# A change to a kernel

A Trainium2 kernel in raw Bass for eight cores. Each change is traced through the code before it is run; then its result is given, and at the end why.

## The inputs

From the reference program:

~~~python
kernel_name = 'mk_recurrent_d2_jaxref_r8_6f845b'
~~~

The reference program's inputs, by name, type and shape, before any split over the cores:

~~~text
L0_attn_x: float32 [4, 512, 256]
L0_attn_Wq: float32 [256, 256]
L0_attn_Wk: float32 [256, 256]
L0_attn_Wv: float32 [256, 256]
L0_attn_Wo: float32 [256, 256]
L0_attn_bo: float32 [256]
L0_ffn_gate_W_packed: int32 [2048, 128]
L0_ffn_gate_scales: float32 [2048, 8]
L0_ffn_up_W_packed: int32 [2048, 128]
L0_ffn_up_scales: float32 [2048, 8]
L0_ffn_down_W_packed: int32 [256, 1024]
L0_ffn_down_scales: float32 [256, 64]
L1_attn_w_q: float32 [256, 2048]
L1_attn_b_q: float32 [2048]
L1_attn_w_k: float32 [256, 2048]
L1_attn_b_k: float32 [2048]
L1_attn_w_v: float32 [256, 2048]
L1_attn_b_v: float32 [2048]
L1_attn_w_o: float32 [2048, 256]
L1_attn_b_o: float32 [256]
L1_ffn_gate_w: float32 [16, 256]
L1_ffn_expert_bias: float32 [16]
L1_ffn_w1: float32 [16, 256, 176]
L1_ffn_w2: float32 [16, 176, 256]
L1_ffn_w3: float32 [16, 256, 176]
L1_ffn_sw1: float32 [256, 352]
L1_ffn_sw2: float32 [352, 256]
L1_ffn_sw3: float32 [256, 352]
~~~

## The kernel

This version passes the check below. Parts that the changes do not touch are left out, as marked.

~~~python
from contextlib import ExitStack
import concourse.bass as bass
import numpy as np
from concourse import mybir
F32 = mybir.dt.float32
F16 = mybir.dt.float16
BF16 = mybir.dt.bfloat16
I32 = mybir.dt.int32
U16 = mybir.dt.uint16
U8 = mybir.dt.uint8
FP8 = mybir.dt.float8e3
ALU = mybir.AluOpType
ACT = mybir.ActivationFunctionType
AX = mybir.AxisListType
P = 128
B, T, D = 4, 512, 256
CORES = 8
SHARERS = CORES // B
NT = T // P
OWN = T // SHARERS
NO = OWN // P
DC = D // P
H0, HD0 = 16, 16
# ... lines 24 to 35 left out
STACK = 3 * HD0
ROWS = STACK + 2
SHIFT = 64.0
SHIFT_PAIR = float(np.full(2, SHIFT, np.float16).view(np.float32)[0])
VCOL, VLO, VPAD = 2 * HD0 + 1, HD0 + 1, 2 * HD0 + 2
KEYPLACE = {0: (0, 0, 0), 1: (1, 0, T), 3: (1, 3 * P, T + 3 * P), 2: (2, 0, 2 * T)}
PTW = 2 * T + 2 * P
ROWPLACE = {3: (0, 0), 2: (1, 0), 0: (1, 3 * P), 1: (2, 0)}
# ... lines 44 to 46 left out
    first = t // SHARERS * SHARERS * P + t % SHARERS
# ... lines 48 to 50 left out
        self.sem, self.n = sem, 0
# ... lines 52 to 56 left out
def split_product(pe, out, lhs, rhs, start, stop):
    mm = None
    n = len(lhs)
    for c in range(n):
        for i, (a, b) in enumerate(((0, 0), (0, 1), (1, 0))):
            mm = pe.matmul(out, lhs[c][a], rhs[c][b], start=start and c == 0 and i == 0,
                           stop=stop and c == n - 1 and i == 2, skip_group_check=True)
    return mm
# ... lines 65 to 68 left out
class LayerNorm:
    def __init__(self, nc, ctx, tag, x, xT, ident, eps_tile, banks, interleaved, xn, parts):
        sb = lambda n, s, d: ctx.enter_context(nc.sbuf_tensor(f"{n}_{tag}", s, d))
        sem = lambda n: ctx.enter_context(nc.semaphore(f"{n}_{tag}"))
        self.x, self.ident, self.banks, self.interleaved, self.xn, self.parts = x, ident, banks, interleaved, xn, parts
# ... lines 74 to 149 left out
        sb = lambda name, shape, dt, c=ctx: c.enter_context(nc.sbuf_tensor("s_" + name, shape, dt))
        stored = ctx.enter_context(nc.semaphore("output_stored"))
        x = sb("x", [P, NT, D], F32)
        xT = sb("xT", [P, 2, DC, T], F16)
        ident, ident_b = sb("ident", [P, P], F16), sb("ident_b", [P, P], BF16)
        zeros = sb("zeros", [P, P], F16)
        eps_tile = sb("eps", [P, 1], F32)
        mine = sb("mine", [P, SHARERS], F32)
        bqkv = [sb(f"b{n}1", [P, H1], F32) for n in "qkv"]
        psum = [ctx.enter_context(nc.psum_tensor(f"bank{i}", [P, 512], F32)) for i in range(8)]
# ... lines 160 to 171 left out
STAGE = 1024
HALF0 = MLP // 2
CODE_SCALE = 2.0 ** 14
GROUPS, SPREAD = 8, P // 8
LOADS = 2
class Fp4Buffers:
    def __init__(self, nc, ctx):
        sb = lambda n, s, d: ctx.enter_context(nc.sbuf_tensor("fp4_" + n, s, d))
        self.codes = [sb(f"codes{m}", [P, MLP], I32) for m in range(3)]
        self.scales = [[sb(f"scale_{n}{m}", [P, MLP], dt) for m in range(3)] for n, dt in (("hi", BF16), ("lo", F16))]
        self.packed = sb("packed", [P, 2, HALF0], U16)
        self.code, self.sign = sb("code", [P, 2, HALF0], U16), sb("sign", [P, 2, HALF0], U16)
        self.each = sb("each", [P, 3, P], F32)
        self.each_hi, self.each_lo = sb("each_hi", [P, 3, P], BF16), sb("each_lo", [P, 3, P], F16)
def layer0(nc, A, x, xT, mine, ident, ident_b, zeros, eps_tile, fp4, wqk1, wv1, bqkv, psum):
    SC = HD0 ** -0.5
    with ExitStack() as c:
        sb = lambda n, s, d, cc=c: cc.enter_context(nc.sbuf_tensor("b0_" + n, s, d))
        sem = lambda n: c.enter_context(nc.semaphore("b0_" + n))
# ... lines 191 to 193 left out
        wqkv = sb("wqkv", [P, 2, DC, 3 * D], F16)
# ... lines 195 to 199 left out
        qs, ks = sb("qs", [P, H0 // 2, T], F16), sb("ks", [P, H0 // 2, T], F16)
        vs = sb("vs", [P, NT, H0, VPAD], F16)
        nm = sb("nm", [P, 4, 2, 2, NT], F32)
        nmp = sb("nmp", [P, 4, 2, 2, 2, NT], F16)
        nmT = sb("nmT", [32, 4, P], F16)
        ex = sb("ex", [P, 2, PTW], F32)
        pT = sb("pT", [P, 2, 2, PTW], F16)
        g4 = sb("g4", [P, 4, T], F32)
        gsq, ga, gt, gb = (g4[:, i, :] for i in range(4))
# ... lines 209 to 220 stand in the diff
        early.close()
        o = sb("o", [P, NT, D], F32)
        orec, osum = sb("orec", [P, NT, 2], F32), sb("osum", [P, NT, 2, HD0], F32)
        oparts = sb("oparts", [P, 2, NT, P], F16)
        oT = sb("oT", [P, DC, 2, T], F16)
        flat = pT[:, :, :, :].rearrange("p a b w -> p (a b w)")
# ... lines 227 to 237 stand in the diff
        codes_loaded = [sem(f"codes_loaded{u}") for u in range(LOADS)]
        scales_loaded = [sem(f"scales_loaded{u}") for u in range(LOADS)]
# ... lines 240 to 247 stand in the diff
            sem(n) for n in ("st_mm", "exp_done", "p_hi", "p_lo", "av_mm", "o_read", "o_done"))
        o_lo, ot_mm, ot_done, wo_mm = (sem(n) for n in ("o_lo", "ot_mm", "ot_done", "wo_mm"))
        g_mm, u_mm, sq_r, ga_r, gt_r, gb_r, gp_r, h_hi, h_lo, d_mm = (
            sem(n) for n in ("g_mm", "u_mm", "sq", "ga", "gt", "gb", "gp", "h_hi", "h_lo", "d_mm"))
# ... lines 252 to 258 stand in the diff
        def piece_parts(i):
            w, m = pieces[i]
            cols = slice(0, STAGE)
            return (wqk1[:, m, 0, cols], wqk1[:, m, 1, cols]) if w == "wqk" else (wv1[:, 0, m, cols], wv1[:, 1, m, cols])
# ... lines 263 to 269 left out
        def w_target(u, nib):
            m, half = UNITS[u]
            cols = slice(half * HALF0, (half + 1) * HALF0)
            if m < 2:
                return wffn[m][:, 0, nib, cols], wffn[m][:, 1, nib, cols]
# ... lines 275 to 280 stand in the diff
        def hidden_lo(eng, s):
            eng.wait_ge(gp_r, s + 1)
            eng.wait_ge(h_hi, s + 1)
            eng.tensor_tensor(hT[:, s % 2, 1, :], gp[:, :], hT[:, s % 2, 0, :], ALU.subtract).then_inc(h_lo, 1)
# ... lines 285 to 288 left out
        def probs_hi(eng, h):
            eng.wait_ge(exp_done, 3 * h + 3)
            if h >= 2:
                eng.wait_ge(av_mm, h - 1)
            if h < P_HI_ON_ACT:
                ins = eng.activation(pT[:, h % 2, 0, :], ex[:, h % 2, :], ACT.Copy)
            else:
# ... lines 296 to 302 stand in the diff
        TURN_STEP = 14
        START_FILL = (14, 2, 7)
        NORM_FILL = 32
        with nc.Block() as block:
            @block.sync
            def _(sp):
# ... lines 309 to 311 left out
                def load_codes(u):
                    m, half = UNITS[u]
                    cols = slice(half * HALF0, (half + 1) * HALF0)
                    if u >= LOADS:
                        sp.wait_ge(codes_loaded[u % LOADS], 16 * (u // LOADS))
                    sp.dma_start(fp4.codes[m][:, cols], A[f"codes{m}"][:, cols]).then_inc(codes_loaded[u % LOADS], 16)
                def spread_scales(u):
                    m, half = UNITS[u]
                    cols = slice(half * HALF0, (half + 1) * HALF0)
                    if u >= LOADS:
                        sp.wait_ge(scales_loaded[u % LOADS], 32 * (u // LOADS))
# ... lines 323 to 346 stand in the diff
                        r = 64 * par + STACK
                        sp.dma_start(qs[r:r + 2, 2 * g:2 * g + 2, :].rearrange("a m (t q) -> a (m t) q", q=P),
                                     nmT[16 * par:16 * par + 16, g, :]).then_inc(nm_rows[g], 16)
# ... lines 350 to 372 stand in the diff
                maxima_in(1)
                maxima_in(2)
                sp.wait_ge(w_done, 4 * len(UNITS))
                sp.wait_ge(qkvo_lo, 4)
                for i, (w, m) in enumerate(pieces):
                    if i >= 2:
                        sp.wait_ge(a_lo[i % 2], i // 2)
                    sp.dma_start(stage[:, i % 2, :], A["wqk1" if w == "wqk" else "wv1"][
                        m * P:(m + 1) * P, 0:STAGE]).then_inc(a_loaded[i % 2], 16)
                    if i == 1:
                        maxima_in(3)
# ... lines 384 to 391 stand in the diff
                for m in (ident, ident_b, causal, causal_t, zeros):
                    pool.memset(m[:, :], 0.0).then_inc(made, 1)
                pool.wait_ge(made, 6)
                for m in (ident, ident_b):
                    pool.affine_select(out=m[:, :], in_=m[:, :], compare_op=ALU.not_equal, fill=1.0, base=0,
                                       pattern=[[-1, P]], channel_multiplier=1).then_inc(made, 1)
                for m, sign in ((causal[:, T - P:T], 1), (causal_t[:, :], -1)):
                    pool.affine_select(out=m, in_=m, compare_op=ALU.is_ge, fill=MASKED, base=0,
                                       pattern=[[-sign, P]], channel_multiplier=sign).then_inc(made, 1)
# ... lines 401 to 417 stand in the diff
                    h = s - 1
# ... lines 419 to 429 left out
            def _(pe):
                def fill(bank, n):
                    zeros4 = zeros[:, :].rearrange("p (a q) -> p a q", a=1).broadcast_to([P, NT, P])
                    for _ in range(n):
                        pe.matmul(bank[:, :].rearrange("p (a q) -> p a q", a=NT), zeros[:, :], zeros4, start=True, stop=True,
                                  skip_group_check=True)
# ... lines 436 to 448 stand in the diff
                            mm = pe.matmul(X[b][:, col:col + w], q[:, i * P:(i + 1) * P], k[:, 0:w], start=True,
                                           stop=True, skip_group_check=True)
                        mm.then_inc(m_mm, 1)
                def maxima_rows(g):
# ... lines 453 to 466 stand in the diff
                            col = KEYPLACE[kb][1]
                            w = T - kb * P
                            pe.matmul(X[b][:, col:col + w], ks[first:first + ROWS, row, kb * P:(kb + 1) * P],
                                      qs[first:first + ROWS, row, kb * P:T], start=n == 0, stop=False,
                                      skip_group_check=True)
                    for b in range(3):
                        for kb in BANKKEYS[b]:
                            col = KEYPLACE[kb][1]
                            mm = pe.matmul(X[b][:, col:col + P], ident_b[:, :], causal_t[:, :], start=False, stop=True,
                                           skip_group_check=True)
                        mm.then_inc(st_mm, 1)
                def weighted(h):
# ... lines 479 to 484 stand in the diff
                        pe.wait_ge(ot_done, 1)
                    for t in range(NT):
                        col = (t * 2 + h % 2) * VCOL
                        for kb in range(t + 1):
                            src = KEYPLACE[kb][2] + (t - kb) * P
                            for a, w in ((0, VCOL), (1, VLO)):
                                mm = pe.matmul(O[:, col:col + w], pT[:, h % 2, a, src:src + P], vs[:, kb, h, 0:w],
                                               start=kb == 0 and a == 0, stop=kb == t and a == 1, skip_group_check=True)
                    mm.then_inc(av_mm, 1)
                def hidden(m, s):
                    bank, done = ((GB, g_mm), (UB, u_mm))[m]
                    if s % 8 == 0:
# ... lines 497 to 502 stand in the diff
                def down(s, tiles):
                    if s % 8 == 0:
                        pe.wait_ge(w_done, 4 * ((s // 8) * 3 + 3))
                    pe.wait_ge(h_lo, s + 1)
                    for t in tiles:
                        mm = split_product(pe, FB[t // 2][:, (t % 2) * D:(t % 2 + 1) * D],
# ... lines 509 to 511 left out
                def output_turn(cc, pairs_read):
                    pe.wait_ge(o_lo, cc + 1)
                    pe.wait_ge(o_read, pairs_read)
                    for a in range(2):
                        for t in range(NT):
                            mm = pe.transpose(TURN[:, (a * NT + t) * P:(a * NT + t + 1) * P], oparts[:, a, t, :], ident[:, :])
                    mm.then_inc(ot_mm, 1)
                pe.wait_ge(made, 10)
                for j in range(2):
                    fill(FB[0], START_FILL[j])
                    ln.tensor(pe, j)
# ... lines 523 to 548 stand in the diff
                    late = h % 4 == 0 and f >= 0
                    if 0 <= h < H0 and not late:
# ... lines 551 to 553 left out
                    if s == H0 + 1:
# ... lines 555 to 562 stand in the diff
                        hidden(1, f)
# ... lines 564 to 600 left out
                    elif 0 <= f - 1 and s != TURN_STEP:
                        down(f - 1, range(NT))
            @block.scalar
# ... lines 604 to 610 stand in the diff
                def unit_pack(u):
                    m, half = UNITS[u]
                    act.wait_ge(codes_loaded[u % LOADS], 16 * (u // LOADS + 1))
                    if u >= 2:
                        act.wait_ge(code_ready, u - 1)
                    act.activation(fp4.packed[:, u % 2, :],
                                   fp4.codes[m][:, half * HALF0:(half + 1) * HALF0].bitcast(U8)[:, 0:4 * HALF0:4],
                                   ACT.Copy).then_inc(pack_done, 1)
# ... lines 619 to 625 left out
                act.activation(fp4.each[:, :, :], fp4.each[:, :, :], ACT.Copy, scale=CODE_SCALE).then_inc(each_split[0], 1)
                act.wait_ge(each_split[0], 1)
                act.activation(fp4.each_hi[:, :, :], fp4.each[:, :, :], ACT.Copy).then_inc(each_split[0], 1)
# ... lines 629 to 655 stand in the diff
                        if h >= 2:
                            act.wait_ge(p_lo, h - 1)
                        for b, (c0, c1) in enumerate(((0, T), (T, 2 * T), (2 * T, PTW))):
# ... lines 659 to 676 left out
                    for u in late_units(s - 1):
                        if u + 1 < len(UNITS):
                            unit_pack(u + 1)
                    for i in piece_steps(s):
# ... lines 681 to 686 stand in the diff
                            act.wait_ge(gb_r, f)
                        act.activation(gt, ga, ACT.Tanh, scale=GELU_K * GELU_C).then_inc(gt_r, 1)
# ... lines 689 to 702 left out
            def _(dve):
                done = Count(bits)
                def unit_bits(u):
                    byte = fp4.packed[:, u % 2, :]
                    dve.wait_ge(pack_done, u + 1)
                    if u:
                        dve.wait_ge(w_done, 4 * u)
                    for nib, (mask, up, sign, top) in enumerate(((0x07, 9, 0x08, 12), (0x70, 5, 0x80, 8))):
                        done(dve.tensor_scalar(fp4.code[:, nib, :], byte, mask, up, ALU.bitwise_and, ALU.logical_shift_left))
# ... lines 712 to 726 stand in the diff
                        dve.wait_ge(m_mm, 3 * h + b + 1)
                        for i in BANKROWS[b]:
                            col = ROWPLACE[i][1]
                            w = (i + 1) * P
                            ins = dve.tensor_tensor_reduce(out=masked[:, b * T + col:b * T + col + w], in0=X[b][:, col:col + w],
                                                           in1=causal[:, T - w:T], scale=-1.0, scalar=-MASKED,
                                                           op0=ALU.add, op1=ALU.min,
                                                           accum_out=nm[:, g, par, m, i:i + 1])
                        ins.then_inc(max_done, 1)
                    if h % 4 == 3:
                        flat = nm[:, g].rearrange("p r m t -> p r (m t)")
                        parts = nmp[:, g].rearrange("p r a m t -> p r a (m t)")
                        dve.wait_ge(max_done, 3 * h + 3)
                        done(dve.tensor_scalar(parts[:, :, 0, :], flat, 1.0 / SHIFT, None, ALU.mult))
                        done.wait(dve)
                        dve.scalar_tensor_tensor(out=parts[:, :, 1, :], in0=flat, scalar=1.0 / SHIFT, in1=parts[:, :, 0, :],
                                                 op0=ALU.mult, op1=ALU.subtract).then_inc(nmp_done, 1)
                o4 = O[:, 0:NT * 2 * VCOL].rearrange("p (t h e) -> p t h e", t=NT, e=VCOL)
                def output_begin(hp):
                    dve.wait_ge(av_mm, 2 * hp + 2)
# ... lines 747 to 754 stand in the diff
                    done.wait(dve)
                    dve.tensor_tensor(osum[:, :, :, :], osum[:, :, :, :], o4[:, :, :, VLO:VCOL], ALU.add).then_inc(o_read, 1)
# ... lines 757 to 760 left out
                def output_parts(cc):
# ... lines 762 to 764 left out
                    half = o[:, :, cc * P:(cc + 1) * P]
# ... lines 766 to 771 stand in the diff
                for j in range(2):
                    ln.vector_shift(dve, j)
                    ln.normalise(dve, j)
                ln.low(dve, 0)
# ... lines 776 to 795 stand in the diff
                        probs_hi(dve, h)
                    if s == H0 + 1:
                        output_begin(H0 // 2 - 1)
                    f = s - FLAG
                    if 0 <= f < NCH0:
# ... lines 801 to 803 left out
                        dve.scalar_tensor_tensor(out=ga, in0=gsq, scalar=1.0 / GELU_C, in1=GB[:, :],
                                                 op0=ALU.add, op1=ALU.mult).then_inc(ga_r, 1)
# ... lines 806 to 813 stand in the diff
                            dve.wait_ge(gp_r, f)
                        dve.scalar_tensor_tensor(out=gb, in0=gt, scalar=1.0, in1=GB[:, :],
                                                 op0=ALU.add, op1=ALU.mult).then_inc(gb_r, 1)
                        dve.wait_ge(u_mm, f + 1)
                        dve.wait_ge(gb_r, f + 1)
                        if f:
                            dve.wait_ge(h_lo, f)
                        dve.scalar_tensor_tensor(out=gp[:, :], in0=gb, scalar=0.5, in1=UB[:, :],
                                                 op0=ALU.mult, op1=ALU.mult).then_inc(gp_r, 1)
# ... lines 823 to 831 stand in the diff
                        output_parts(0)
                    if s == STEPS - 1:
# ... lines 834 to 843 stand in the diff
                def twice_silu(i):
# ... lines 845 to 872 left out
SHARE_ROWS = SHARE_LO + E + 1
# ... lines 874 to 879 left out
class Pieces:
    def __init__(self, nc, ctx, A, wqk, wv, wo, experts):
        sem = lambda n: ctx.enter_context(nc.semaphore(n))
        self.A, self.wqk, self.wv, self.wo, self.experts = A, wqk, wv, wo, experts
        self.stage = ctx.enter_context(nc.sbuf_tensor("s_stage_pieces", [P, 2, PIECE1], F32))
        self.loaded = [sem(f"piece_loaded{i}") for i in range(2)]
# ... lines 886 to 891 left out
        self.early = H1
# ... lines 893 to 895 left out
        kind, k = self.order[i][0:2]
        A, full = self.A, self.stage[:, i % 2, :]
        if kind in ("wqk", "wv"):
# ... lines 899 to 936 left out
    bank = psum[(0, 4)[m] + n % 2]
    for u, ch in enumerate(PAIRS[n]):
        mm = split_product(pe, bank[:, u * OWN:(u + 1) * OWN],
                           [[experts.w13[m][:, a, c2, ch * P:(ch + 1) * P] for a in range(2)] for c2 in range(DC)],
                           [[xo[:, a, c2, :] for a in range(2)] for c2 in range(DC)], True, True)
    return mm
def attention1(nc, A, xT, xo, mine, ident, ident_b, zeros, wqk, wv, wo, bqkv, experts, pieces, psum):
    SC = HD1 ** -0.5
    NI = H1
    KEYS = [BLOCK * (j + 1) for j in range(NO)]
    FILLS = (1, 0)
# ... lines 948 to 952 left out
    with ExitStack() as c:
        sb = lambda n, s, d: c.enter_context(nc.sbuf_tensor("a_" + n, s, d))
        sem = lambda n: c.enter_context(nc.semaphore("a_" + n))
# ... lines 956 to 965 left out
        idle = sb("idle", [P, 1], F32)
# ... lines 967 to 969 left out
        SB, TB, JB, AO, FB = psum[0:2], psum[2:4], psum[4:6], psum[6], psum[7]
# ... lines 971 to 973 left out
        LOGITS, TURN = AO[:, OWN:OWN + NO * E], AO[:, OWN:2 * OWN].bitcast(F16)
        LOGITS_STEP, SHARE_STEP = 2, 11
        wg32, wg = sb("wg32", [P, DC, E], F32), sb("wg", [P, 2, DC, E], F16)
        bias = sb("bias", [P, E], F32)
# ... lines 978 to 990 left out
        s_mm, biased, exp_done = sem("s_mm"), sem("bias_ready"), sem("exp_done")
# ... lines 992 to 995 left out
        made, mask_done = sem("made"), sem("mask_done")
# ... lines 997 to 1251 left out
                def maxima(n, f):
                    i = FILLS[f]
                    w = KEYS[i]
                    dve.wait_ge(s_mm, n * 2 + f + 1)
                    if n == 0:
                        dve.wait_ge(mask_done, 1)
                    if f == 0 and n >= 2:
                        dve.wait_ge(exp_done, n * 2 - 2)
                        dve.wait_ge(pn_lo, n - 1)
                    dve.tensor_tensor_reduce(out=ex[:, n % 2, PCOL[i]:PCOL[i] + w], in0=SB[f][:, 0:w],
                                             in1=unseen.rearrange("p a k -> p (a k)")[:, 2 * BLOCK - w:2 * BLOCK],
                                             scale=-SC, scalar=-MASKED, op0=ALU.add, op1=ALU.min,
                                             accum_out=nbias[:, n % 2, i:i + 1]).then_inc(biased, 1)
# ... lines 1265 to 1363 left out
        sb = lambda n, s, d: c.enter_context(nc.sbuf_tensor("m_" + n, s, d))
        sem = lambda n: c.enter_context(nc.semaphore("m_" + n))
# ... lines 1366 to 1369 left out
        GB, CB, UB, FB = psum[0:2], psum[2:4], psum[4:6], psum[6]
# ... lines 1371 to 1499 left out
        codes, scales = i[f"L0_ffn_{name}_W_packed"], i[f"L0_ffn_{name}_scales"]
# ... lines 1501 to 1549 left out
    for core in range(CORES):
        out[core // SHARERS, core % SHARERS::SHARERS] = r.results[core]["out_x"]
    return out
~~~

## The check

Each version is built for the chip and then run in the instruction-level simulator with its race detector on. The run must end, and the outputs must be finite and agree with the reference within bounds. A version can fail by a data race, a semaphore race, a deadlock, NaN or inf, wrong values, a read of memory that it has not written, or a refusal by the build. The simulator fills memory that was never written with NaN and refuses most reads of bytes that still belong to an earlier tile.

## Change 1, to the kernel above

~~~diff
--- before.py
+++ after.py
@@ -209,12 +209,14 @@
         et, eb = g4[:, 0:2, :], g4[:, 2:4, :]
         gp = sb("gp", [P, T], F32)
         idle = sb("idle", [P, 1], F32)
+        shift_rows = sb("shift_rows", [P, 2], F32)
         hT = sb("hT", [P, 2, 2, T], F16)
         early = ExitStack()
         qst = ex[:, :, :].rearrange("p a w -> p (a w)")[:, 0:DC * 3 * D].rearrange("p (c n) -> p c n", c=DC)
         ost = gp[:, :].rearrange("p (c n) -> p c n", c=DC)
         bost = stage[0:1, 0, 0:D]
         raw = sb("raw", [P, 2, 4, T], F16, early)
+        pick = sb("pick", [P, 2, 2, P // HD0, 4, HD0], F16, early)
         xn = hT[:, :, :, :].rearrange("p a b t -> p (a b t)").bitcast(F32).rearrange("p (j t d) -> p j t d", j=2, d=D)
         xn_parts = sb("xn_parts", [P, 2, 2, 2, DC, P], F16, early)
         ln = LayerNorm(nc, early, "ln0", x, xT, ident, eps_tile, psum[4:6], True, xn, xn_parts)
@@ -227,11 +229,13 @@
         xn1 = flat[:, 0:4 * T].bitcast(F32).rearrange("p (j t d) -> p j t d", j=2, d=D)
         parts1 = flat[:, 4 * T:8 * T].rearrange("p (j a t c q) -> p j a t c q", j=2, a=2, t=2, c=DC)
         ln1 = LayerNorm(nc, c, "ln1", x, xT, ident, eps_tile, psum[4:6], False, xn1, parts1)
-        scr = nc.dram_tensor("qk_stacks", [4, P // HD0, STACK, T], F16, kind="Internal").ap()
+        scr = nc.dram_tensor("qk_stacks", [2, P // HD0, STACK, T], F16, kind="Internal").ap()
         rows = [nc.dram_tensor(f"scale_rows_{n}", [3, GROUPS, MLP], dt, kind="Internal").ap()
                 for n, dt in (("hi", BF16), ("lo", F16))]
         X, O, GB, UB, FB = psum[0:3], psum[3], psum[4], psum[5], psum[6:8]
         TURN = O[:, :].bitcast(F16)
+        def nm_bank(g):
+            return TURN if g else FB[1][:, :].bitcast(F16)
         x_loaded = [sem(f"x_loaded{j}") for j in range(2)]
         qk_loaded, vo_loaded, biases, other, made = (
             sem(n) for n in ("qk_loaded", "vo_loaded", "biases_loaded", "other_loaded", "constants_made"))
@@ -240,8 +244,10 @@
         each_loaded, each_split, each_out = sem("each_loaded"), [sem(f"each_part{a}") for a in range(2)], sem("each_out")
         pack_done, bits, code_ready, w_done = sem("packed"), sem("bits"), sem("code_ready"), sem("w_done")
         qkvo_hi, qkvo_lo = sem("qkvo_hi"), sem("qkvo_lo")
-        qk_mm, raw_hi, raw_lo, v_mm, v_hi, v_lo = (sem(n) for n in ("qk_mm", "raw_hi", "raw_lo", "v_mm", "v_hi", "v_lo"))
-        spilled, stacked = [sem(f"spilled{i}") for i in range(4)], [sem(f"stacked{i}") for i in range(2)]
+        qkv_mm, qkv_hi, qkv_lo, picks_made, shift_made = (
+            sem(n) for n in ("qkv_mm", "qkv_hi", "qkv_lo", "picks_made", "shift_made"))
+        tile_mm, tile_on_dve, tile_on_act = (sem(n) for n in ("tile_mm", "tile_on_dve", "tile_on_act"))
+        spilled, stacked = [sem(f"spilled{i}") for i in range(2)], sem("stacked")
         m_mm, max_done, nmp_done, nm_mm, nmT_done = (sem(n) for n in ("m_mm", "max", "nm_parts", "nm_mm", "nmT"))
         nm_rows = [sem(f"nm_rows{g}") for g in range(4)]
         st_mm, exp_done, p_hi, p_lo, av_mm, o_read, o_done = (
@@ -252,7 +258,10 @@
         x_done = [sem(f"x_done{i}") for i in range(2)]
         e_t, e_q = (sem(n) for n in ("e_tanh", "e_q"))
         a_loaded, a_hi, a_lo = [sem(f"a_loaded{i}") for i in range(2)], sem("a_hi"), [sem(f"a_lo{i}") for i in range(2)]
-        CHUNK_ORDER = (0, 2, 1, 3)
+        O_, GB_, UB_, FB0_, FB1_ = psum[3:8]
+        QKV = [("chunk", 0, O_), ("chunk", 2, FB1_), ("chunk", 1, GB_), ("chunk", 3, UB_),
+               ("values", 0, FB0_), ("values", 1, O_)]
+        TILE_BANKS = (UB_, FB0_, O_, FB1_, GB_, UB_, FB0_, O_)
         UNITS = [(m, half) for half in range(2) for m in range(3)]
         pieces = [("wqk", m) for m in range(2 * DC)] + [("wv", m) for m in range(DC)]
         PIECES_FROM = 12
@@ -275,6 +284,17 @@
             v = wdown[:, :, :, :].rearrange("p a (j n) d -> p a n j d", n=2)
             j = slice(half * NCH0 // 4, (half + 1) * NCH0 // 4)
             return v[:, 0, nib, j, :], v[:, 1, nib, j, :]
+        def unit_weights(eng, u, nib):
+            m, half = UNITS[u]
+            cols = slice(half * HALF0, (half + 1) * HALF0)
+            eng.wait_ge(code_ready, u + 1)
+            eng.wait_ge(scales_loaded[u % LOADS], 32 * (u // LOADS + 1))
+            shaped = (lambda ap: ap) if m < 2 else (lambda ap: ap.rearrange("p (j d) -> p j d", d=D))
+            for a, target in enumerate(w_target(u, nib)):
+                eng.tensor_tensor(target, shaped(fp4.code[:, nib, :].bitcast(F16)), shaped(fp4.scales[a][m][:, cols]),
+                                  ALU.mult).then_inc(w_done, 1)
+        def maxima_heads(s):
+            return {0: (), 1: (4,), 2: (5, 6), 3: (7,)}.get(s, (s + LEAD,) if s + LEAD < H0 else ())
         def head_place(h):
             return h % 2 * 64, h // 2
         P_HI_ON_ACT = 12
@@ -296,7 +316,7 @@
                 ins = eng.tensor_copy(pT[:, h % 2, 0, :], ex[:, h % 2, :])
             ins.then_inc(p_hi, 1)
         def late_units(s):
-            return {0: [1], 1: [2], 4: [3], 6: [4], 8: [5]}.get(s, [])
+            return {1: [2], 4: [3], 6: [4], 8: [5]}.get(s, [])
         FLAG = 2
         LEAD = 4
         STEPS = NCH0 + FLAG + 1
@@ -323,24 +343,17 @@
                     for a in range(2):
                         src = rows[a][m][:, cols].rearrange("g (r n) -> g r n", r=1).broadcast_to([GROUPS, SPREAD, HALF0])
                         sp.dma_start(fp4.scales[a][m][:, cols], src).then_inc(scales_loaded[u % LOADS], 16)
-                def stack(half):
-                    for i in (2 * half, 2 * half + 1):
-                        ch = CHUNK_ORDER[i]
-                        sp.wait_ge(raw_hi, i + 1)
-                        for slot in ((0, 2), (0, 1))[ch // 2]:
-                            sp.dma_start(scr[ch][:, slot * HD0:(slot + 1) * HD0, :], raw[:, 0, ch, :]).then_inc(spilled[ch], 16)
-                        slot = (1, 2)[ch // 2]
-                        sp.wait_ge(raw_lo, i + 1)
-                        sp.dma_start(scr[ch][:, slot * HD0:(slot + 1) * HD0, :], raw[:, 1, ch, :]).then_inc(spilled[ch], 16)
-                    for i in (2 * half, 2 * half + 1):
-                        ch = CHUNK_ORDER[i]
-                        dst = (qs, ks)[ch // 2]
-                        sp.wait_ge(spilled[ch], 3 * 16)
-                        if half == 0 and ch // 2:
-                            sp.wait_ge(made, 13)
-                        for par in range(2):
-                            sp.dma_start(dst[64 * par:64 * par + STACK, half * 4:half * 4 + 4, :],
-                                         scr[ch].rearrange("(m par) r t -> par r m t", par=2)[par]).then_inc(stacked[half], 16)
+                def spill(i, a):
+                    sp.wait_ge((qkv_hi, qkv_lo)[a], 3 + i)
+                    for slot in (((0, 2), (0, 1))[i] if a == 0 else ((1,), (2,))[i]):
+                        sp.dma_start(scr[i][:, slot * HD0:(slot + 1) * HD0, :], raw[:, a, 2 * i + 1, :]).then_inc(spilled[i], 16)
+                def stack(i):
+                    sp.wait_ge(spilled[i], 3 * 16)
+                    if i:
+                        sp.wait_ge(made, 13)
+                    for par in range(2):
+                        sp.dma_start((qs, ks)[i][64 * par:64 * par + STACK, 4:8, :],
+                                     scr[i].rearrange("(m par) r t -> par r m t", par=2)[par]).then_inc(stacked, 16)
                 def maxima_in(g):
                     sp.wait_ge(nmT_done, g + 1)
                     for par in range(2):
@@ -350,23 +363,27 @@
                 sp.dma_start(fp4.each[:, :, :], A["scales"].rearrange("p (m n) -> p m n", m=3)).then_inc(each_loaded, 16)
                 w0 = A["wqkv0"].rearrange("(c p) n -> p c n", p=P)
                 sp.dma_start(qst[:, :, 0:2 * D], w0[:, :, 0:2 * D]).then_inc(qk_loaded, 16)
+                load_codes(0)
                 sp.dma_start(qst[:, :, 2 * D:3 * D], w0[:, :, 2 * D:3 * D]).then_inc(vo_loaded, 16)
-                sp.dma_start(ost, A["wo0"].rearrange("(c p) n -> p c n", p=P)).then_inc(vo_loaded, 16)
-                load_codes(0)
-                load_codes(1)
                 for a, part in enumerate((fp4.each_hi, fp4.each_lo)):
                     sp.wait_ge(each_split[a], 2 - a)
                     sp.dma_start(rows[a].rearrange("m g (s n) -> (g s) m n", n=P), part[:, :, :]).then_inc(each_out, 16)
                 sp.wait_ge(each_out, 32)
                 spread_scales(0)
+                sp.dma_start(ost, A["wo0"].rearrange("(c p) n -> p c n", p=P)).then_inc(other, 16)
                 sp.dma_start(mine[:, :], A["mine"]).then_inc(other, 16)
                 sp.dma_start(bost, A["bo0"]).then_inc(other, 16)
-                stack(0)
+                load_codes(1)
                 spread_scales(1)
                 load_codes(2)
+                for i in range(2):
+                    spill(i, 0)
+                maxima_in(0)
                 spread_scales(2)
-                stack(1)
-                maxima_in(0)
+                for i in range(2):
+                    spill(i, 1)
+                for i in range(2):
+                    stack(i)
                 for u in range(3, len(UNITS)):
                     load_codes(u)
                     spread_scales(u)
@@ -384,8 +401,7 @@
                 for dst, n in zip(bqkv, "qkv"):
                     sp.dma_start(dst[:, :], A[f"b{n}1"]).then_inc(biases, 16)
                 sp.wait_ge(biases, 3 * 16)
-                for half in range(2):
-                    sp.wait_ge(stacked[half], 4 * 16)
+                sp.wait_ge(stacked, 4 * 16)
             @block.gpsimd
             def _(pool):
                 pool.memset(eps_tile[:, :], EPS).then_inc(made, 1)
@@ -401,17 +417,24 @@
                 pool.memset(vs[:, :, :, HD0:VLO], 1.0).then_inc(made, 1)
                 for n, first in enumerate((32, 96)):
                     pool.wait_ge(made, 11 + n)
-                    pool.memset(ks[first:first + 32, :, :].bitcast(F32), SHIFT_PAIR).then_inc(made, 1)
+                    pool.memset(ks[first:first + 32, 4:8, :].bitcast(F32), SHIFT_PAIR).then_inc(made, 1)
                 pool.wait_ge(made, 13)
                 pool.memset(ones[:, :], 1.0).then_inc(made, 1)
+                pool.memset(pick[:, :, :, :, :, :], 0.0).then_inc(picks_made, 1)
+                pool.wait_ge(picks_made, 1)
+                by_head = ident[:, :].rearrange("p (h d) -> p h d", d=HD0)
+                for qk, a, slot in ((0, 0, 0), (0, 1, 1), (0, 0, 2), (1, 0, 0), (1, 0, 1), (1, 1, 2)):
+                    pool.tensor_copy(pick[:, qk, a, :, slot, :], by_head).then_inc(picks_made, 1)
                 pool.wait_ge(each_split[0], 2)
                 pool.tensor_tensor(fp4.each_lo[:, :, :], fp4.each[:, :, :], fp4.each_hi[:, :, :],
                                    ALU.subtract).then_inc(each_split[1], 1)
-                for i, (cols, loaded, count) in enumerate(((slice(0, 2 * D), qk_loaded, 16), (slice(2 * D, 3 * D), vo_loaded, 32))):
+                for i, (cols, loaded, count) in enumerate(((slice(0, 2 * D), qk_loaded, 16), (slice(2 * D, 3 * D), vo_loaded, 16))):
                     pool.wait_ge(loaded, count)
                     pool.wait_ge(qkvo_hi, i + 1)
                     pool.tensor_tensor(wqkv[:, 1, :, cols], qst[:, :, cols], wqkv[:, 0, :, cols],
                                        ALU.subtract).then_inc(qkvo_lo, 1)
+                for nib in range(2):
+                    unit_weights(pool, 0, nib)
                 pool.wait_ge(qkvo_hi, 3)
                 pool.tensor_tensor(wo[:, 1, :, :], ost, wo[:, 0, :, :], ALU.subtract).then_inc(qkvo_lo, 1)
                 for s in range(STEPS):
@@ -436,13 +459,17 @@
                 def maxima_scores(h):
                     first, row = head_place(h)
                     q, k = qs[first:first + STACK, row, :], ks[first:first + STACK, row, :]
-                    if h % 8 == 0:
-                        pe.wait_ge(stacked[h // 8], 4 * 16)
+                    if h < 8:
+                        pe.wait_ge(tile_on_dve, 1)
+                        pe.wait_ge(tile_on_act, 2 * (h // 2) + 1)
+                    elif h == 8:
+                        pe.wait_ge(stacked, 4 * 16)
+                    keys_behind = {4: 0, 5: 1, 6: 1}.get(h, h - LEAD - 1)
                     for b in range(3):
                         if h:
                             pe.wait_ge(max_done, 3 * (h - 1) + b + 1)
-                        if h > LEAD:
-                            pe.wait_ge(exp_done, 3 * (h - LEAD - 1) + b + 1)
+                        if keys_behind >= 0:
+                            pe.wait_ge(exp_done, 3 * keys_behind + b + 1)
                         for i in BANKROWS[b]:
                             col = ROWPLACE[i][1]
                             w = (i + 1) * P
@@ -453,14 +480,16 @@
                     pe.wait_ge(nmp_done, g + 1)
                     if g:
                         pe.wait_ge(o_read, 2 * g - 1)
-                    pe.transpose(TURN[0:32, 0:P], nmp[:, g].rearrange("p r a m t -> p (r a m t)"),
+                    else:
+                        pe.wait_ge(tile_on_act, 3)
+                    pe.transpose(nm_bank(g)[0:32, 0:P], nmp[:, g].rearrange("p r a m t -> p (r a m t)"),
                                  ident[:, :]).then_inc(nm_mm, 1)
                 def key_scores(h):
                     first, row = head_place(h)
                     if h % 4 == 0:
                         pe.wait_ge(nm_rows[h // 4], 32)
                     for b in range(3):
-                        pe.wait_ge(max_done, 3 * min(h + LEAD, H0 - 1) + b + 1)
+                        pe.wait_ge(max_done, 3 * (h + LEAD - 1 if h < 2 else min(h + LEAD, H0 - 1)) + b + 1)
                         if h + LEAD >= H0:
                             pe.wait_ge(exp_done, 3 * (h - 1) + b + 1)
                         for n, kb in enumerate(BANKKEYS[b]):
@@ -479,6 +508,8 @@
                     pe.wait_ge(p_lo, h + 1)
                     if h % 2 == 0 and h:
                         pe.wait_ge(o_read, h // 2)
+                    elif h == 0:
+                        pe.wait_ge(tile_on_act, 7)
                     if h % 4 in (0, 2):
                         pe.wait_ge(nmT_done, min((h + 2) // 4 + 1, 4))
                     if h + 2 == TURN_STEP:
@@ -497,6 +528,8 @@
                         pe.wait_ge(w_done, 4 * ((s // 8) * 3 + m + 1))
                     if s:
                         pe.wait_ge((gb_r, gp_r)[m], s)
+                    else:
+                        pe.wait_ge(tile_on_act, (4, 5)[m])
                     split_product(pe, bank[:, :],
                                   [[wffn[m][:, a, c2, s * P:(s + 1) * P] for a in range(2)] for c2 in range(DC)],
                                   [[xT[:, a, c2, :] for a in range(2)] for c2 in range(DC)], True, True).then_inc(done, 1)
@@ -523,26 +556,44 @@
                 fill(FB[0], START_FILL[2])
                 pe.wait_ge(qkvo_lo, 1)
                 ln.wait_copied(pe)
-                QB = (psum[0], psum[1], psum[2], psum[3])
-                for i, ch in enumerate(CHUNK_ORDER):
-                    col = (ch // 2) * D + (ch % 2) * P
-                    split_product(pe, QB[i][:, :],
-                                  [[wqkv[:, a, c2, col:col + P] for a in range(2)] for c2 in range(DC)],
-                                  [[xT[:, a, c2, :] for a in range(2)] for c2 in range(DC)], True, True).then_inc(qk_mm, 1)
-                pe.wait_ge(qkvo_lo, 2)
-                for t in range(NT):
-                    mm = split_product(pe, (GB, UB)[t // 2][:, (t % 2) * D:(t % 2 + 1) * D],
-                                       [[xT[:, a, c2, t * P:(t + 1) * P] for a in range(2)] for c2 in range(DC)],
-                                       [[wqkv[:, a, c2, 2 * D:3 * D] for a in range(2)] for c2 in range(DC)], True, True)
-                    if t % 2:
-                        mm.then_inc(v_mm, 1)
-                for f in range(2):
-                    pe.matmul(FB[f][:, :], zeros[:, :], xT[:, 0, 0, :], start=True, stop=False, skip_group_check=True)
-                pe.wait_ge(raw_lo, 4)
-                pe.wait_ge(v_lo, 2)
+                def projection(i):
+                    kind, n, bank = QKV[i]
+                    if i == 3:
+                        pe.wait_ge(tile_on_dve, 1)
+                    elif i > 3:
+                        pe.wait_ge(tile_on_act, i - 3)
+                    if kind == "values":
+                        for t in (2 * n, 2 * n + 1):
+                            mm = split_product(pe, bank[:, (t % 2) * D:(t % 2 + 1) * D],
+                                               [[xT[:, a, c2, t * P:(t + 1) * P] for a in range(2)] for c2 in range(DC)],
+                                               [[wqkv[:, a, c2, 2 * D:3 * D] for a in range(2)] for c2 in range(DC)], True, True)
+                    else:
+                        col = (n // 2) * D + (n % 2) * P
+                        mm = split_product(pe, bank[:, :],
+                                           [[wqkv[:, a, c2, col:col + P] for a in range(2)] for c2 in range(DC)],
+                                           [[xT[:, a, c2, :] for a in range(2)] for c2 in range(DC)], True, True)
+                    mm.then_inc(qkv_mm, 1)
+                def stack_tile(i):
+                    row, qk = i // 2, i % 2
+                    pe.wait_ge(qkv_lo, (1, 2, 2, 2, 3, 4, 5, 6)[i])
+                    for a in range(2):
+                        mm = pe.matmul(TILE_BANKS[i][:, :], pick[:, qk, a, 2 * row:2 * row + 2].rearrange("p h s d -> p (h s d)"),
+                                       raw[:, a, 2 * qk, :], start=a == 0, stop=a == 1, skip_group_check=True)
+                    mm.then_inc(tile_mm, 1)
+                for i in range(3):
+                    projection(i)
+                pe.wait_ge(picks_made, 7)
+                for i in range(4):
+                    stack_tile(i)
                 for h in range(LEAD):
                     maxima_scores(h)
+                    if h == 1:
+                        pe.wait_ge(qkvo_lo, 2)
+                    if h < 3:
+                        projection(3 + h)
                 maxima_rows(0)
+                for i in range(4, 8):
+                    stack_tile(i)
                 for s in range(STEPS):
                     h = s - 1
                     f = s - FLAG
@@ -555,8 +606,13 @@
                         weighted(h - 1)
                     if 0 <= h < H0 and late:
                         key_scores(h)
-                    if s + LEAD < H0:
-                        maxima_scores(s + LEAD)
+                    if s == 1:
+                        pe.wait_ge(tile_on_act, 6)
+                        pe.wait_ge(nmT_done, 1)
+                        for f2 in range(2):
+                            pe.matmul(FB[f2][:, :], zeros[:, :], xT[:, 0, 0, :], start=True, stop=False, skip_group_check=True)
+                    for m in maxima_heads(s):
+                        maxima_scores(m)
                     if s % 4 == 0 and 0 < s < H0:
                         maxima_rows(s // 4)
                     if 0 <= f < NCH0:
@@ -604,7 +660,7 @@
             def _(act):
                 def maxima_out(g):
                     act.wait_ge(nm_mm, g + 1)
-                    act.activation(nmT[:, g, :], TURN[0:32, 0:P], ACT.Copy).then_inc(nmT_done, 1)
+                    act.activation(nmT[:, g, :], nm_bank(g)[0:32, 0:P], ACT.Copy).then_inc(nmT_done, 1)
                 def piece_hi(i):
                     act.wait_ge(a_loaded[i % 2], 16 * (i // 2 + 1))
                     act.activation(piece_parts(i)[0], stage[:, i % 2, :], ACT.Copy).then_inc(a_hi, 1)
@@ -629,27 +685,44 @@
                 act.wait_ge(qk_loaded, 16)
                 act.activation(wqkv[:, 0, :, 0:2 * D], qst[:, :, 0:2 * D], ACT.Copy).then_inc(qkvo_hi, 1)
                 ln.copy_out(act, 0)
-                act.wait_ge(vo_loaded, 32)
+                unit_pack(0)
+                act.wait_ge(vo_loaded, 16)
                 act.activation(wqkv[:, 0, :, 2 * D:3 * D], qst[:, :, 2 * D:3 * D], ACT.Copy).then_inc(qkvo_hi, 1)
-                for i, ch in enumerate(CHUNK_ORDER):
-                    act.wait_ge(qk_mm, i + 1)
-                    act.activation(raw[:, 0, ch, :], psum[i][:, :], ACT.Copy,
-                                   scale=SC if ch < 2 else 1.0).then_inc(raw_hi, 1)
-                    if i == 2:
-                        unit_pack(0)
-                for i in range(2):
-                    act.wait_ge(v_mm, i + 1)
-                    act.activation(vs[:, 2 * i:2 * i + 2, :, 0:HD0],
-                                   (GB, UB)[i][:, :].rearrange("p (t h d) -> p t h d", t=2, d=HD0),
-                                   ACT.Copy).then_inc(v_hi, 1)
+                def projected_hi(i):
+                    kind, n, bank = QKV[i]
+                    act.wait_ge(qkv_mm, i + 1)
+                    if kind == "chunk":
+                        ins = act.activation(raw[:, 0, n, :], bank[:, :], ACT.Copy, scale=SC if n < 2 else 1.0)
+                    else:
+                        ins = act.activation(vs[:, 2 * n:2 * n + 2, :, 0:HD0],
+                                             bank[:, :].rearrange("p (t h d) -> p t h d", t=2, d=HD0), ACT.Copy)
+                    ins.then_inc(qkv_hi, 1)
+                def tile_out(i):
+                    row, qk = i // 2, i % 2
+                    act.wait_ge(tile_mm, i + 1)
+                    if qk:
+                        ins = act.activation(ks[:, row, :], TILE_BANKS[i][:, :], ACT.Identity, bias=shift_rows[:, 1:2])
+                    else:
+                        ins = act.activation(qs[:, row, :], TILE_BANKS[i][:, :], ACT.Copy)
+                    ins.then_inc(tile_on_act, 1)
+                for i in range(3):
+                    projected_hi(i)
+                act.wait_ge(shift_made, 2)
+                for i in range(1, 4):
+                    tile_out(i)
+                projected_hi(3)
                 unit_pack(1)
+                projected_hi(4)
+                act.wait_ge(other, 48)
                 act.activation(wo[:, 0, :, :], ost, ACT.Copy).then_inc(qkvo_hi, 1)
-                act.wait_ge(other, 32)
+                projected_hi(5)
                 act.activation(bo[:, 0, :], bost, ACT.Copy).then_inc(qkvo_hi, 1)
+                act.activation(idle[:, :], eps_tile[:, :], ACT.Exp)
+                maxima_out(0)
+                for i in range(4, 8):
+                    tile_out(i)
                 for k in range(SHARERS):
                     act.activation(own[:, k, :], ident[:, :], ACT.Copy, scale=mine[:, k:k + 1]).then_inc(qkvo_hi, 1)
-                act.activation(idle[:, :], eps_tile[:, :], ACT.Exp)
-                maxima_out(0)
                 for s in range(STEPS):
                     h = s - 1
                     if 0 <= h < H0:
@@ -681,6 +754,8 @@
                         piece_hi(i)
                     if 0 <= h < P_HI_ON_ACT:
                         probs_hi(act, h)
+                    if s == 1:
+                        unit_pack(2)
                     if 0 <= f < NCH0:
                         act.wait_ge(ga_r, f + 1)
                         if f:
@@ -712,15 +787,6 @@
                         done(dve.tensor_scalar(fp4.sign[:, nib, :], byte, sign, top, ALU.bitwise_and, ALU.logical_shift_left))
                     done.wait(dve)
                     dve.tensor_tensor(fp4.code[:, :, :], fp4.code[:, :, :], fp4.sign[:, :, :], ALU.bitwise_or).then_inc(code_ready, 1)
-                def unit_weights(u, nib):
-                    m, half = UNITS[u]
-                    cols = slice(half * HALF0, (half + 1) * HALF0)
-                    dve.wait_ge(code_ready, u + 1)
-                    dve.wait_ge(scales_loaded[u % LOADS], 32 * (u // LOADS + 1))
-                    shaped = (lambda ap: ap) if m < 2 else (lambda ap: ap.rearrange("p (j d) -> p j d", d=D))
-                    for a, target in enumerate(w_target(u, nib)):
-                        dve.tensor_tensor(target, shaped(fp4.code[:, nib, :].bitcast(F16)), shaped(fp4.scales[a][m][:, cols]),
-                                          ALU.mult).then_inc(w_done, 1)
                 def maxima(h):
                     g, par, m = h // 4, h % 2, h % 4 // 2
                     for b in range(3):
@@ -747,8 +813,8 @@
                     if hp:
                         dve.wait_ge(o_done, hp)
                     else:
-                        for ch in CHUNK_ORDER:
-                            dve.wait_ge(spilled[ch], 3 * 16)
+                        for i in range(2):
+                            dve.wait_ge(spilled[i], 3 * 16)
                     done(dve.reciprocal(orec[:, :, :], o4[:, :, :, HD0]))
                     done(dve.tensor_copy(osum[:, :, :, :], o4[:, :, :, 0:HD0]))
                 def output_end(hp):
@@ -766,6 +832,11 @@
                     done(dve.tensor_copy(oparts[:, 0], half))
                     done.wait(dve)
                     dve.tensor_tensor(oparts[:, 1], half, oparts[:, 0], ALU.subtract).then_inc(o_lo, 1)
+                dve.wait_ge(made, 8)
+                dve.tensor_reduce(out=shift_rows[:, 0:1], in_=ident[:, :].rearrange("p (b r) -> p b r", b=2)[:, :, STACK:P // 2],
+                                  op=ALU.add, axis=AX.XY).then_inc(shift_made, 1)
+                dve.wait_ge(shift_made, 1)
+                dve.tensor_scalar(shift_rows[:, 1:2], shift_rows[:, 0:1], SHIFT, None, ALU.mult).then_inc(shift_made, 1)
                 for j in range(2):
                     ln.vector_stats(dve, j, x_loaded[j], 16)
                     ln.vector_moments(dve, j)
@@ -776,20 +847,28 @@
                 ln.high(dve, 1)
                 ln.low(dve, 1)
                 ln.copy_out(dve, 1)
-                for i, ch in enumerate(CHUNK_ORDER):
-                    dve.wait_ge(raw_hi, i + 1)
-                    dve.scalar_tensor_tensor(out=raw[:, 1, ch, :], in0=psum[i][:, :], scalar=SC if ch < 2 else 1.0,
-                                             in1=raw[:, 0, ch, :], op0=ALU.mult, op1=ALU.subtract).then_inc(raw_lo, 1)
+                def projected_lo(i):
+                    kind, n, bank = QKV[i]
+                    dve.wait_ge(qkv_hi, i + 1)
+                    if kind == "chunk":
+                        ins = dve.scalar_tensor_tensor(out=raw[:, 1, n, :], in0=bank[:, :], scalar=SC if n < 2 else 1.0,
+                                                       in1=raw[:, 0, n, :], op0=ALU.mult, op1=ALU.subtract)
+                    else:
+                        tiles = slice(2 * n, 2 * n + 2)
+                        ins = dve.tensor_tensor(vs[:, tiles, :, VLO:VCOL],
+                                                bank[:, :].rearrange("p (t h d) -> p t h d", t=2, d=HD0),
+                                                vs[:, tiles, :, 0:HD0], ALU.subtract)
+                    ins.then_inc(qkv_lo, 1)
                 unit_bits(0)
                 for i in range(2):
-                    dve.wait_ge(v_hi, i + 1)
-                    dve.tensor_tensor(vs[:, 2 * i:2 * i + 2, :, VLO:VCOL],
-                                      (GB, UB)[i][:, :].rearrange("p (t h d) -> p t h d", t=2, d=HD0),
-                                      vs[:, 2 * i:2 * i + 2, :, 0:HD0], ALU.subtract).then_inc(v_lo, 1)
-                for nib in range(2):
-                    unit_weights(0, nib)
+                    projected_lo(i)
+                dve.wait_ge(tile_mm, 1)
+                dve.tensor_copy(qs[:, 0, :], TILE_BANKS[0][:, :]).then_inc(tile_on_dve, 1)
                 for h in range(LEAD):
                     maxima(h)
+                for i in range(2, 6):
+                    projected_lo(i)
+                unit_bits(1)
                 for s in range(STEPS):
                     h = s - 1
                     if P_HI_ON_ACT <= h < H0:
@@ -806,8 +885,11 @@
                     if s == H0 + 1:
                         output_end(H0 // 2 - 1)
                         output_parts(1)
-                    if s + LEAD < H0:
-                        maxima(s + LEAD)
+                    for m in maxima_heads(s):
+                        maxima(m)
+                    if s == 1:
+                        for nib in range(2):
+                            unit_weights(dve, 1, nib)
                     if 0 <= f < NCH0:
                         dve.wait_ge(gt_r, f + 1)
                         if f:
@@ -823,9 +905,9 @@
                     if 0 <= h - 1 < H0 - 1 and (h - 1) % 2:
                         output_begin((h - 1) // 2)
                         output_end((h - 1) // 2)
-                    if s == 1:
+                    if s == 3:
                         dve.wait_ge(qkvo_lo, 3)
-                        dve.wait_ge(other, 32)
+                        dve.wait_ge(other, 48)
                         dve.wait_ge(qkvo_hi, 4)
                         dve.tensor_tensor(bo[:, 1, :], bost, bo[:, 0, :], ALU.subtract).then_inc(qkvo_lo, 1)
                     if s == 10:
@@ -834,10 +916,10 @@
                         hidden_lo(dve, f - 1)
                         piece_lo(dve, len(pieces) - 1)
                     for u in late_units(s - 1):
-                        unit_weights(u, 1)
+                        unit_weights(dve, u, 1)
                     for u in late_units(s):
                         unit_bits(u)
-                        unit_weights(u, 0)
+                        unit_weights(dve, u, 0)
                     for i in piece_steps(s):
                         if i < len(pieces) - 1:
                             piece_lo(dve, i)
~~~

### Trace

1. Hunks in order.
- `shift_rows` and `pick` are new SBUF tensors; `pick` sits in `early`.
- `scr` shrinks to two chunks. `nm_bank(g)` picks FB[1] for g=0, else TURN.
- The qkv semaphores are renamed, and `QKV` and `TILE_BANKS` assign banks 3 to 7.
- `unit_weights(eng, ...)` and `maxima_heads` are new; `late_units` loses step 0.
- SP: `spill`/`stack`; `wo0` now counts on `other` (48); `load_codes` is reordered.
- Pool: `ks` memset on rows 4:8, pick copies, `vo_loaded` 16, unit 0 weights before the `wo` subtract.
- PE: new waits, `projection`, `stack_tile`, FB zeroing at s=1.
- ACT: `projected_hi`, `tile_out`, `unit_pack(2)` at s=1, `own` later.
- DVE: shift reduction, `projected_lo`, unit 1 weights at s=1, and the `bo` low part moved from s=1 to s=3.

2. Are the stacked rows right? `pick` column h*64+slot*16+d selects raw row h*16+d. For q, hi goes to slots 0 and 2 and lo to slot 1; for k, hi to 0 and 1 and lo to 2. The removed `stack` used the same slots. Slot 3 is zero. The reduction over `[STACK:P // 2]` gives 1 on partitions 48-63 and 112-127; times 64 it is the key bias, where the old memset left 64. Copying through a 0/1 matrix is exact for fp16.

3. Who writes these operands first? `made` reaches 8 after `ident_b`'s select, so DVE's wait covers `ident`. `picks_made` is 1+6=7, and PE waits for 7. `shift_made` is 2, which ACT awaits before the first tile. Pool reads `ident` after `made` 13. The bias is an SBUF [P,1] fp32 column, legal for ScalarE. The reduction writes fp32. Pool touches only SBUF.

4. PSUM banks. Projections 0, 1, 2 use banks 3, 7, 4. Tile 0 uses bank 5; tile 1 bank 6; tile 2 bank 3 after `qkv_lo` 2; tile 3 bank 7 after `qkv_lo` 2. Projection 3 rewrites bank 5 after `tile_on_dve` 1; projection 4 bank 6 after `tile_on_act` 1; projection 5 bank 3 after 2. The transpose takes bank 7 after `tile_on_act` 3. Tiles 4 to 7 wait for `qkv_lo` 3, 4, 5, 6, which free banks 4, 5, 6, 3. Later, hidden waits 4 and 5, the FB zeroing 6 with `nmT_done` 1, and `weighted(0)` waits 7. Each matches the tile read last from that bank.

5. Do the X banks collide under the new head schedule? The order is key 0, maxima 4; key 1, maxima 5 and 6; key 2, maxima 7; key 3, maxima 8. `keys_behind` gives 0, 1, 1, 2, 3 for heads 4 to 8. `key_scores` waits for maxima through 3, 4, 6, 7, 8. For head 12, `keys_behind` is 7, and key 7 stands just before it at s=8. The last head, 15, waits for key 10, at s=11. These fit.

6. Can the startup stall? ACT does hi 0-2 and tiles 1-3, then hi 3, 4, 5, the maxima copy and tiles 4-7. DVE does lo 0-1, tile 0, maxima 0-3, then lo 2-5. PE's maxima 0 needs tiles 0 and 1 only, and projections 3-5 need tiles 0-2. `maxima_rows(0)` needs maxima 3, not lo 2-5. SP issues all three `other` DMAs before its first spill wait. No cycle appears. Heads 8 to 15 wait for `stacked` 64, which is four DMAs.

7. Code buffers. Pool multiplies unit 0 after `code_ready` 1. `unit_bits(1)` waits for `w_done` 4, all Pool's. DVE adds 4 at s=1, and `unit_bits(2)` waits for 8. `unit_pack(2)` waits for `code_ready` 1 before it reuses `packed` slot 0. These close.

8. Early memory reused by `o` and `osum`: does PE still read `raw` or `pick`? `output_begin(0)` waits for `av_mm` 2, issued after tile 7 on PE. The Trainium skill's TensorE page says matmuls complete in program order, so the reads are over. The two spilled chunks are awaited too. `qst` lies in `ex`; the first exp follows a PE wait for `qkvo_lo` 2, so Pool's `qst` reads are over.

9. The moved wait. `ost = gp[:, :]`, so the `wo0` staging is the memory of `gp`. Pool reads it in `pool.tensor_tensor(wo[:, 1, :, :], ost, ...)`, which raises `qkvo_lo` to 3. DVE first writes `gp` at f=0, s=2: `dve.scalar_tensor_tensor(out=gp[:, :], ...)`. Before the change DVE passed `dve.wait_ge(qkvo_lo, 3)` at s=1, one step ahead of that write. Now the wait stands under `if s == 3:`, after it.

10. Does another chain order the Pool read before that write? The write waits for `u_mm` 1 and `gb_r` 1; `gp_r` and `h_lo` waits apply only for f>0. Hidden(1,0) waits for `w_done` 8: four increments from Pool's unit 0, which precede the `wo` subtract in Pool's program, and four from DVE. That says nothing about the subtract. The subtract itself waits for `qkvo_hi` 3, which orders ACT's read only.

11. Could `p_lo` supply it? Its producer is not printed; if it is Pool's loop, `p_lo` 1 follows the subtract. ACT waits for `p_lo` only from h=2, at s=3. PE waits in `weighted(0)`. Line 555's `weighted(h - 1)` stands under `if s == H0 + 1:`, so the ordinary call is elsewhere. `weighted(2)` waits for `nmT_done` 2, made possible by `maxima_rows(1)` at s=4, so in passing code it must follow that call. Directly after come `if 0 <= f < NCH0:` and `hidden(1, f)`. Hence `weighted(0)` comes after `hidden(1, 0)`, and `u_mm` 1 does not carry `p_lo` 1.

12. The gate side: `gb_r` 1 comes from `g_mm` 1, hidden(0,0), whose call is left out. If it stood after `weighted(0)`, a chain would exist. The three missing lines 551-553, just after the key-score condition, leave room for an earlier call, but that is not printed. The other waits up to s=2 (`exp_done` of keys 0 and 1, `m_mm`, `code_ready`, `nm_rows[0]`) do not include the subtract. The one-row `bost` read is still protected, since SP awaits `qkvo_lo` 4.

13. Weighing. Values, PSUM, startup waits and head order hold up. The total space cannot be formed with lines missing; `pick` adds 4 KiB per partition. The first fault expected is Pool's read of `ost` against DVE's first write of `gp`, with no printed wait between them. Pool carries unit 0's weights ahead of the read, but the race does not need the timing to come out badly. The forecast is a data race, less sure for the unseen gate call.

Verdict before the run: it fails with a data race (chance of passing: 27 in 100).

### Result

The version failed with a data race.

~~~text
RaceCondition: Single-core race (core 0)
WRITE(b0_gp) without proper synchronization with prior op READ(b0_gp) which is Pool instruction #34, but this WRITE is only synchronized with Pool instructions through #33.
Prior Instruction I-190 :  PL TensorTensor wait:S[b0_qkvo_hi]>=3 out=[dt.float16@b0_wo_set+512:[[1024, 128], [1, 512]]] in=[dt.float32@b0_gp_set:[[512, 128], [1, 512]], dt.float16@b0_wo_set:[[1024, 128], [1, 512]]] op=AluOpType.subtract  update:S[b0_qkvo_lo]++1
Current Instruction I-2243 : DVE TensorScalarPtr wait:S[b0_gb]>=1 out=[dt.float32@b0_gp_set:[[512, 128], [1, 512]]] in=[dt.float32@b0_g4_set+1536:[[2048, 128], [1, 512]], 0.5, dt.float32@bank5_set:[[512, 128], [1, 512]]] op0=AluOpType.mult reverse0=False op1=AluOpType.mult reverse1=False apply_transpose=False is_tensor_scalar_addr=False is_scalar_tensor_tensor=True is_tensor_tensor_scan=False negate_second_output=False  update:S[b0_gp]++1
~~~

## Trying a fix

Steps 9 and 10 found this fault: I-190 is Pool's `wo` subtract reading `ost`, I-2243 DVE's first `gp` write; its waits cover Pool through #33, not #34. The repair makes that write wait for `qkvo_lo` 3, leaving the `bo` work at s=3.

~~~diff
--- before.py
+++ after.py
@@ -901,4 +901,6 @@
                         if f:
                             dve.wait_ge(h_lo, f)
+                        else:
+                            dve.wait_ge(qkvo_lo, 3)
                         dve.scalar_tensor_tensor(out=gp[:, :], in0=gb, scalar=0.5, in1=UB[:, :],
                                                  op0=ALU.mult, op1=ALU.mult).then_inc(gp_r, 1)
~~~

`qkvo_lo` reaches 3 only with Pool's subtract, so the read of `ost` is over when `gp` is first written. Pool reaches it before its step loop and needs `qkvo_hi` 3, which ACT raises before its own loop, so the new wait closes no cycle. No count or buffer changes. The remaining risk is a second fault later in the run, such as another reused buffer or a left-out wait, hidden until now by the early stop. Chance of passing: 82 in 100.

The patched version passed the check.

The run confirms that the added wait closes the race and starts no deadlock; the patched version was not run on a chip. It cures the fault. DVE gives up only the freedom to pass its first `gp` write ahead of Pool's subtract, and the change stays whole. With that wait in place, the `dve.wait_ge(qkvo_lo, 3)` under `if s == 3:` adds no order; no run tested its removal.

## Why change 1 failed

Engines are ordered only by semaphores, and a wait covers another engine's instruction only if its count, directly or through a chain of further waits, includes that instruction or one ordered after it. The code and the message decide this, and the Trainium skill's overview agrees on the first half. Before the change, DVE's `qkvo_lo` 3 wait at s=1 protected `ost`. On a chip, a late Pool could compute the low part of `wo` from hidden values; how often was not run.

The trace in hindsight. Steps 9 and 10 decided it, and both hold: the wait moved behind the write at s=2, and `w_done` 8 ends just before the subtract. Step 11 rested on an inferred place for the ordinary `weighted` call, and step 12 left open whether the unseen hidden(0, 0) call follows `weighted(0)`. The message settles that doubt as far as it matters: no chain, printed or not, carries the Pool read to this write. The pass of the patched version, with one added wait, shows that no second fault in the banks, startup order or head schedule trips the check.

To carry over. When a semaphore wait is moved to a later loop step, list every buffer it protected, views under another name such as `ost` on `gp` included, and find the first write of each that now precedes it. Check that a remaining wait, alone or through a chain of waits, covers the reading instruction itself, and not only the one before it on that engine.
